# Transformer layer: linear attention, causal softmax attention and a routed expert layer

A Trainium2 kernel in raw Bass, and a series of changes to it. Each change is traced through the code, then its result is given.

The kernel handles eight batches in `run_bodies`, and in the bodies the four compute engines take their work from `order.steps`, so one step list, with `rel` naming the next, current or previous batch, fixes the program order on all four. Each of sixteen heads has main steps `M`, `S` and `V`, with projections, linear attention chunks and router work placed between them as side steps by `put`. Tensor engine fills of the kinds in `SIDE_DVE` and `SIDE_ACT` alternate between the two banks of `side_bank`: `ring` gives each fill its bank and the fill two places earlier, whose release is awaited on `s_ed` or `s_ea`. `Order.value` turns a step into the semaphore count that it reaches in a given body. After the bodies, tokens are scattered by expert, passed through the expert products and gathered back.

## The inputs

The reference program's inputs, by name, type and shape:

~~~text
L0_attn_x: float32 [8, 512, 128]
L0_attn_Wq: float32 [128, 128]
L0_attn_Wk: float32 [128, 128]
L0_attn_Wv: float32 [128, 128]
L0_attn_Wb: float32 [16, 128]
L0_attn_bb: float32 [16]
L0_attn_Wo: float32 [128, 128]
L0_attn_bo: float32 [128]
L0_attn_scale: float32 [128]
L0_ffn_g1: float32 [128]
L0_ffn_g2: float32 [128]
L0_ffn_wq: float32 [128, 1024]
L0_ffn_wk: float32 [128, 256]
L0_ffn_wv: float32 [128, 256]
L0_ffn_wo: float32 [1024, 128]
L0_ffn_router_w: float32 [128, 8]
L0_ffn_router_b: float32 [8]
L0_ffn_w1: float32 [8, 128, 256]
L0_ffn_w2: float32 [8, 128, 256]
L0_ffn_w3: float32 [8, 256, 128]
~~~

## The kernel

This version passes the check below. Parts that the changes do not touch are left out, as marked.

~~~python
import concourse.bass as bass
from concourse import mybir
from contextlib import ExitStack
F32 = mybir.dt.float32
F32R = mybir.dt.float32r
I32 = mybir.dt.int32
BF16 = mybir.dt.bfloat16
U32 = mybir.dt.uint32
ALU = mybir.AluOpType
ACT = mybir.ActivationFunctionType
AX = mybir.AxisListType
B, T, D = 8, 512, 128
P = 128
NT = T // P
LH, LD = 16, 8
LV = LD + 1
HQ, HKV, HD = 16, 4, 64
G = HQ // HKV
E, HID = 8, 256
CAP = (B * T) // 8
SG = 4
NS = -(-(B * NT + E - 1) // SG) * SG
NG = NS // SG
EPS = 1e-6
LN_EPS = 1e-5
CONST = [("ident", P), ("mask_qk", P), ("mask_kq", P), ("upto", P), ("ones", P), ("quad", G),
         ("diag", LH * LV), ("iota", E), ("less", E), ("steps", B * NT), ("tiles", NS),
         ("cos_l", T), ("sin_l", T), ("cos_s", T), ("sin_s", T)]
COFF = {}
_at = 0
for _n, _w in CONST:
    COFF[_n] = (_at, _w)
    _at += _w
NCONST = _at
ROWS = [("bb", LH), ("bo", D), ("scale", D), ("g2", D), ("router_b", E)]
ROFF = {}
_at = 0
for _n, _w in ROWS:
    ROFF[_n] = (_at, _w)
    _at += _w
NROWS = _at
def body_steps():
    side = {n: [] for n in range(HQ)}
    def put(n, at, *steps):
        side[n] += [(at, st) for st in steps]
    def project(n, at, kind, rel, i):
        put(n, at, (kind, rel, (i, 0)))
        put(n, at + 1, (kind, rel, (i, 1)))
        put(n, at + 2, (kind + "H", rel, i))
        put(n, at + 4, (kind + "L", rel, i))
    for n, rel, i in [(1, -1, 7)] + [(2 * i + 3, 0, i) for i in range(7)]:
        for part in range(NT):
            put(n, part + 1, ("RC", rel, (i, part)))
        put(n, NT + 1, ("RM", rel, i))
    project(0, 0, "Q", 0, 6)
    project(0, 2, "K", 0, 3)
    project(0, 4, "Q", 0, 7)
    put(0, 9, ("VP", 0, 0), ("VP", 0, 1))
    put(0, 1, ("WO", -1, 6))
    put(1, 9, ("WO", -1, 7))
    put(2, 1, ("H1", -1, 0))
    put(2, 3, ("H1R", -1, 0), ("XR", 0, 0))
    put(2, 4, ("LN", 1, 0))
    put(2, 6, ("LNR", 1, 0), ("LM", 1, 0))
    put(3, 0, ("LMR", 1, 0))
    put(3, 1, ("XN", 1, 0))
    put(3, 2, ("XG", 1, 0))
    put(3, 4, ("XH", 1, 0))
    put(3, 6, ("XL", 1, 0), ("XF", -1, 0))
    put(3, 7, ("BL", 1, 0))
    put(4, 1, ("BX", 1, 0))
    project(4, 0, "Q", 1, 0)
    project(4, 2, "K", 1, 0)
    put(4, 6, ("BE", 1, 0), ("LG", -1, 0))
    put(4, 8, ("G2", -1, 0))
    for i in range(HQ // 2 - 2):
        put(2 * i + 4, 1, ("WO", 0, i))
    put(5, 1, ("LP", 1, 0))
    put(5, 2, ("LP", 1, 1))
    put(5, 4, ("EE", 1, 0))
    put(5, 5, ("LP", 1, 2))
    put(5, 6, ("LP", 1, 3))
    put(6, 1, ("EE", 1, 1), ("DX", -1, 0))
    project(6, 0, "Q", 1, 1)
    put(6, 3, ("PC", -1, 0))
    put(6, 5, ("P2", -1, 0))
    put(7, 1, ("LE", 1, 0), ("LE", 1, 1))
    put(7, 2, ("LB", 1, 0))
    put(7, 4, ("LB", 1, 1))
    put(7, 5, ("LV", 1, 0), ("LQ", 1, 0))
    project(8, 0, "Q", 1, 2)
    project(8, 2, "K", 1, 1)
    put(8, 7, ("RK", -1, 0))
    put(9, 6, ("R2", -1, 0))
    project(10, 0, "Q", 1, 3)
    for n, at, c in ((9, 1, 0), (11, 1, 1), (13, 1, 2), (14, 3, 3)):
        put(n - 1, 6, ("CQ", 1, c))
        put(n, at, ("CK", 1, c))
        for q in range(4):
            put(n, at + 1 + q, ("CS", 1, (c, q)))
        put(n + 1, 1, ("CO", 1, c))
        put(n + 1, 2, ("CU", 1, c))
    project(12, 0, "Q", 1, 4)
    project(12, 2, "K", 1, 2)
    project(14, 0, "Q", 1, 5)
    put(14, 6, ("YC", 0, 0))
    put(15, 3, ("LT", 1, 0))
    put(15, 5, ("LY", 1, 0))
    put(15, 8, ("LYR", 1, 0))
    steps = []
    for n in range(HQ):
        m, r = (n + 4, 0) if n + 4 < HQ else (n + 4 - HQ, 1)
        main = [("M", r, (m, 0)), ("S", 0, (n, 0)), ("M", r, (m, 1)), ("S", 0, (n, 1)), ("M", r, (m, 2)),
                ("S", 0, (n, 2)), ("M", r, (m, 3)), ("V", 0, n - 1) if n else ("V", -1, HQ - 1)]
        for at, st in enumerate(main):
            steps += [x for a, x in side[n] if a == at]
            steps.append(st)
        steps += [x for a, x in side[n] if a > len(main) - 1]
        if n % G == G - 1:
            steps.append(("T", 0, (n + 1) // G) if n + 1 < HQ else ("T", 1, 0))
    return steps
SIDE_DVE = ("Q", "K", "XN", "XG", "BL", "LP", "LB", "CS", "CO", "CU", "LY", "LG", "PC", "RK")
SIDE_ACT = ("T", "VP", "LV", "CK", "LT", "XF")
COUNTED = {
    "fill": SIDE_DVE + SIDE_ACT, "ed": SIDE_DVE, "ea": SIDE_ACT, "sc": ("M",), "mx": ("M",),
    "ex": ("S",), "p": ("S",), "pv": ("V",), "o": ("V",), "rec": ("RC",), "nrm": ("RM",), "wo": ("WO",),
    "hi": ("XN", "XH", "QH", "KH"), "xl": ("XL",), "rot": ("QH", "KH"), "low": ("QL", "KL"),
    "var": ("LN", "LM", "H1", "LY"), "rstd": ("LN", "LM", "H1", "LY"), "norm": ("LNR", "LMR"),
    "xf": ("H1R",), "res": ("XR",), "elu": ("EE",), "eluexp": ("EE",), "lphi": ("LE",), "zbe": ("BX",),
    "beta": ("BE",), "lin": ("LQ",), "qm": ("CQ",), "st": ("CU",), "ylp": ("YC",), "la": ("LYR",),
    "oh": ("G2",), "share": ("RK",), "top": ("LG",), "dif": ("DX",), "dexp": ("DX",), "pick": ("P2",), "rk": ("R2",),
}
class Order:
    def __init__(self):
        full = body_steps()
        self.steps, self.at, self.total = {}, {}, {}
        for b in (-1, 0, 1, B - 1, B):
            mine = [st for st in full if 0 <= b + st[1] < B]
            self.steps[b] = mine
            self.at[b], self.total[b] = {}, {}
# ... lines 141 to 147 left out
    def base(self, b, body, name):
        t = {k: v[name] for k, v in self.total.items()}
        if body == -1:
            return 0
        if body == 0:
            return t[-1]
        if body == 1:
            return b * t[1] + (t[-1] + t[0] - t[1])
        done = t[-1] + t[0] + (B - 2) * t[1]
        return done if body == B - 1 else done + t[B - 1]
    def value(self, b, body, name, kind, rel, i):
        own = self.at[body].get((name, kind, rel, i))
        if own is not None:
            return self.base(b, body, name) + own
        before = {0: (-1,), 1: (0, 1), B - 1: (1,), B: (B - 1,), -1: ()}[body]
        back = [self.total[q][name] - self.at[q][name, kind, rel + 1, i] for q in before
                if (name, kind, rel + 1, i) in self.at[q]]
        if not back:
            return None
        assert len(back) == len(before), (name, kind, rel, i)
        return self.base(b, body, name) - min(back)
    def last(self, body, name, steps):
        b = 2 if body == 1 else body
        counts = [(self.value(b, body, name, *st), st) for st in steps if st is not None and st[0] in COUNTED[name]]
        counts = [c for c in counts if c[0] is not None]
        return max(counts, key=lambda c: c[0])[1] if counts else None
    def ring(self, body):
        fills = {b: [st for st in self.steps[b] if st[0] in SIDE_DVE + SIDE_ACT] for b in self.steps}
        assert len(fills[1]) % 2 == 0, {b: len(f) for b, f in fills.items()}
        before = {0: -1, 1: 1, B - 1: 1, B: B - 1}.get(body)
        start = self.base(1, body, "fill") % 2 if body != 1 else (len(fills[-1]) + len(fills[0])) % 2
        lead = [(k, r - 1, i) for k, r, i in fills[before][-2:]] if before is not None else [None, None]
        both = lead + fills[body]
        return {st: ((start + n) % 2, both[n]) for n, st in enumerate(fills[body])}
def attention_kernel(nc, x, w_lin, w_lout, w_att, w_out, w_up, w_down, w_router, g1, rows, consts, out):
    ctx = ExitStack()
    with ctx:
        def sb(name, shape, dt=F32):
            return ctx.enter_context(nc.sbuf_tensor(name, shape, dt))
        def sem(name):
            return ctx.enter_context(nc.semaphore(name))
# ... lines 189 to 194 left out
        def const(name):
            a, w = COFF[name]
            return c_all[:, a:a + w]
        def row(name):
            a, w = ROFF[name]
            return rows_sb[:, a:a + w]
# ... lines 201 to 203 left out
        def pick_row(n, r):
            return ident_r[0:n, r:r + 1].to_broadcast([n, P])
        NW = 2 * HQ * HD + 4 * HKV * HD + HKV * HD
# ... lines 207 to 250 left out
        NPT = P * (NT * (NT + 1) // 2)
# ... lines 252 to 293 left out
        sorted_x = nc.dram_tensor("sorted_x", (NS * P, D), F32).ap()
        sorted_y = nc.dram_tensor("sorted_y", (NS * P, D), F32).ap()
        partial = nc.dram_tensor("partial", (B, P, NT * D), F32).ap()
        bank = [ctx.enter_context(nc.psum_tensor(f"bank{i}", [P, 512], F32)) for i in range(8)]
# ... lines 298 to 352 left out
        s_wexp = sem("s_wexp")
        s_xs = sem("s_xs")
        s_xst = sem("s_xst")
        s_xstc = sem("s_xstc")
        s_eup = sem("s_eup")
        s_ehc = sem("s_ehc")
        s_ehp = sem("s_ehp")
        s_ehg = sem("s_ehg")
        s_eht = sem("s_eht")
        s_ehtc = sem("s_ehtc")
        s_ey = sem("s_ey")
        s_ys = sem("s_ys")
        s_yst = sem("s_yst")
        s_ysfree = sem("s_ysfree")
        s_yg = [sem("s_yg0"), sem("s_yg1")]
        s_pin = sem("s_pin")
        s_fin = sem("s_fin")
        s_done = sem("s_done")
        block = ctx.enter_context(nc.Block())
        xv = x.rearrange("b (n p) d -> b p n d", p=P)
        sxv = sorted_x.rearrange("(i k p) d -> i p k d", k=SG, p=P)
        syv = sorted_y.rearrange("(i k p) d -> i p k d", k=SG, p=P)
        ov = out.rearrange("b (n p) d -> b p n d", p=P)
        NLOAD = 8
        CHAIN = 65
        order = Order()
        WQ, WQX, WK, WKX, WV = 0, 1024, 2048, 2560, 3072
        POFF = [sum(T - P * i for i in range(j)) for j in range(NT)]
        PIECES = [[0], [1], [2, 3]]
        PROJ = ["Q0", "K0", "Q1", "Q2", "K1", "Q3", "Q4", "K2", "Q5", "Q6", "K3", "Q7"]
        score_bank, exp_bank, out_bank, wo_bank, side_bank = bank[0:2], bank[2:4], bank[4], bank[5], bank[6:8]
        def bcast(ap, n):
            return ap.unsqueeze(2).to_broadcast([ap.shape[0], ap.shape[1], n])
        def tile(ap, n):
            return ap[:, n * P:(n + 1) * P]
        def when(eng, semaphore, value):
            if value is not None:
                eng.wait_ge(semaphore, value)
        def before(step, n, per_batch):
            k = step - n
            return (0, k) if k >= 0 else (-1, k + per_batch)
        def run_bodies(eng, body):
            body(-1, -1)
            body(0, 0)
            with eng.Fori(1, B - 1) as b:
                body(b, 1)
            body(B - 1, B - 1)
            body(B, B)
        @block.sync
        def _(sp):
            sp.dma_start(xt[:, :, :], xv[0]).then_inc(s_x, 16)
            sp.dma_start(c_all[:, :], consts).then_inc(s_load, 16)
            sp.dma_start(wlin[:, :], w_lin).then_inc(s_load, 16)
            sp.dma_start(watt[:, :], w_att).then_inc(s_load, 16)
# ... lines 407 to 459 left out
        ROOTS = {"LN": (2, 3), "LM": (4, 5), "H1": (6, 7), "LY": (8, 9)}
        @block.gpsimd
        def _(pool):
# ... lines 463 to 469 left out
            def body(b, which):
                for kind, rel, i in order.steps[which]:
                    if kind in ROOTS:
                        pool.wait_ge(s_var, order.value(b, which, "var", kind, rel, i))
                        a, o = ROOTS[kind]
                        nc.gpsimd.tensor_tensor(st[:, o, :], st[:, a, :], half[:, :], ALU.pow).then_inc(s_rstd, 1)
            run_bodies(pool, body)
            pool.wait_ge(s_zero, 16 * (NS // SG))
# ... lines 478 to 480 left out
                pool.indirect_dma_start(sorted_x[:, :], bass.IndirectOffsetOnAxis(ap=slot[:, t:t + 1], axis=0),
                                        xf_all[:, t, :], None).then_inc(s_scat, 16)
            pool.wait_ge(s_yst, 16 * (NS // SG))
            for i in range(B):
                if i >= 2:
                    pool.wait_ge(s_fin, i - 1)
                for n in range(NT):
                    t = i * NT + n
                    pool.indirect_dma_start(yg[i % 2][:, n, :], None, sorted_y[:, :],
                                            bass.IndirectOffsetOnAxis(ap=slot[:, t:t + 1], axis=0))\
                        .then_inc(s_yg[i % 2], 16)
        @block.tensor
        def _(pe):
            pe.wait_ge(s_const, 1)
            pe.wait_ge(s_load, 16 * NLOAD)
            def split_product(out_, lh, ll, rh, rl):
                nc.tensor.matmul(out_, lh, rh, start=True, stop=False)
                nc.tensor.matmul(out_, lh, rl, start=False, stop=False)
                return nc.tensor.matmul(out_, ll, rh, start=False, stop=True)
            def body(b, which):
                ring = order.ring(which)
                def at(name, kind, rel, i):
                    return order.value(b, which, name, kind, rel, i)
                for kind, rel, i in order.steps[which]:
                    if (kind, rel, i) in ring:
                        k, old = ring[kind, rel, i]
                        bk = side_bank[k]
                        by_dve = {"BL": ("XN", rel, 0), "LT": ("CO", rel, NT - 1)}.get(kind)
                        by_act = {"CO": ("LV", rel, 0), "CU": ("CK", rel, i), "LY": ("LT", rel, 0),
                                  "LG": ("XF", rel, 0)}.get(kind)
                        read = order.last(which, "ed", [by_dve, old])
                        if read is not None:
                            pe.wait_ge(s_ed, at("ed", *read))
                        read = order.last(which, "ea", [by_act, old])
                        if read is not None:
                            pe.wait_ge(s_ea, at("ea", *read))
                    if kind == "M":
                        n, qt = i
                        r, k = before(n * NT + qt, 2, HQ * NT)
                        when(pe, s_mx, at("mx", "M", rel + r, (k // NT, k % NT)))
                        if qt == 0:
                            parts = [("QL", rel, n // 2), ("KL", rel, n // G)]
                            pe.wait_ge(s_low, at("low", *order.last(which, "low", parts)))
                        w = (qt + 1) * P
                        bk = score_bank[qt % 2]
                        nc.tensor.matmul(bk[:, 0:w], tile(qs[:, n, :], qt), kh[:, n // G, 0:w], start=True, stop=False)
                        nc.tensor.matmul(bk[:, w - P:w], ident_b, mask_qk_b, start=False, stop=True).then_inc(s_sc, 1)
                    elif kind == "T":
                        pe.wait_ge(s_mx, at("mx", "M", rel, (i * G + G - 1, NT - 1)))
                        for qt in range(NT):
                            last = nc.tensor.transpose(tile(bk[0:G, :], qt), negm[:, i % 2, qt, :], const("ident"))
                        last.then_inc(s_fill, 1)
                    elif kind == "S":
                        n, piece = i
                        h = n // G
                        if n % G == 0 and piece == 0:
                            pe.wait_ge(s_ea, at("ea", "T", rel, h))
                        r, k = before(n * 3 + piece, 2, HQ * 3)
                        when(pe, s_p, at("p", "S", rel + r, (k // 3, k % 3)))
# ... lines 540 to 549 left out
                    elif kind == "V":
                        pe.wait_ge(s_p, at("p", "S", rel, (i, 2)))
                        if i == 0:
                            pe.wait_ge(s_ea, at("ea", "VP", rel, 1))
                        r, k = before(i, 1, HQ)
                        when(pe, s_o, at("o", "V", rel + r, k))
# ... lines 556 to 569 left out
                    elif kind in ("XN", "XG"):
                        pe.wait_ge(s_norm, at("norm", {"XN": "LNR", "XG": "LMR"}[kind], rel, 0))
                        src = {"XN": xn, "XG": xg}[kind]
                        for n in range(NT):
                            last = nc.tensor.transpose(tile(bk, n), src[:, n, :], const("ident"))
                        last.then_inc(s_fill, 1)
                    elif kind == "BL":
                        for n in range(NT):
                            last = split_product(bk[:, n * LH:(n + 1) * LH], tile(xn_h, n), tile(xn_l, n),
                                                 wlin_h[:, 5 * D:], wlin_l[:, 5 * D:])
                        last.then_inc(s_fill, 1)
                    elif kind == "LP":
                        w = slice(i * D, (i + 1) * D)
                        split_product(bk[:, :], wlin_h[:, w], wlin_l[:, w], xn_h[:, :], xn_l[:, :]).then_inc(s_fill, 1)
                    elif kind == "LV":
                        for n in range(NT):
                            last = split_product(tile(bk, n), tile(xn_h, n), tile(xn_l, n),
                                                 wlin_h[:, 4 * D:5 * D], wlin_l[:, 4 * D:5 * D])
                        last.then_inc(s_fill, 1)
                    elif kind == "VP":
                        for k in range(2):
                            n = 2 * i + k
                            last = split_product(bk[:, k * 256:(k + 1) * 256], tile(xg_h, n), tile(xg_l, n),
                                                 watt_h[:, WV:WV + 256], watt_l[:, WV:WV + 256])
                        last.then_inc(s_fill, 1)
                    elif kind in ("Q", "K"):
                        pe.wait_ge(s_xl, at("xl", "XL", rel, 0))
                        k, x_ = i
                        o = {"Q": (WQ, WQX), "K": (WK, WKX)}[kind][x_] + k * P
                        split_product(bk[:, :], watt_h[:, o:o + P], watt_l[:, o:o + P], xg_h[:, :], xg_l[:, :])\
                            .then_inc(s_fill, 1)
                    elif kind == "LB":
                        pe.wait_ge(s_beta, at("beta", "BE", rel, 0))
                        for n in range(NT):
                            last = nc.tensor.matmul(tile(bk, n), bet[i][:, n, :, :].rearrange("p h d -> p (h d)"),
                                                    const("ident"), start=True, stop=True)
                        last.then_inc(s_fill, 1)
                    elif kind == "CK":
                        pe.wait_ge(s_lin, at("lin", "LQ", rel, 0))
                        nc.tensor.transpose(bk[:, 0:P], tile(kl, i), const("ident")).then_inc(s_fill, 1)
                    elif kind == "CS":
                        c, q = i
                        pe.wait_ge(s_qm, at("qm", "CQ", rel, c))
                        r = slice(32 * q, 32 * q + 32)
                        nc.tensor.matmul(bk[:, :], kl[r, c * P:(c + 1) * P],
                                         qm[r, c % 2, :, :].rearrange("p g t -> p (g t)"),
                                         start=True, stop=True).then_inc(s_fill, 1)
                    elif kind == "CO":
                        if i >= 1:
                            pe.wait_ge(s_st, at("st", "CU", rel, i - 1))
                        nc.tensor.matmul(bk[:, 0:LH * LV], tile(ql, i), state[:, :], start=True, stop=False,
                                         skip_group_check=True)
                        pe.wait_ge(s_ed, at("ed", "CS", rel, (i, 3)))
                        for hd in range(LH):
                            last = nc.tensor.matmul(bk[:, hd * LV:(hd + 1) * LV], am[:, hd, :],
                                                    v9[:, i, hd, :], start=False, stop=True, skip_group_check=True)
                        last.then_inc(s_fill, 1)
                    elif kind == "CU":
                        nc.tensor.matmul(bk[:, 0:LH * LV], kt[:, :], v9[:, i, :, :].rearrange("p h e -> p (h e)"),
                                         start=True, stop=True).then_inc(s_fill, 1)
                    elif kind == "LT":
                        for n in range(NT):
                            last = nc.tensor.transpose(tile(bk, n), at_l[:, n, :], const("ident"))
                        last.then_inc(s_fill, 1)
                    elif kind == "LY":
                        for n in range(NT):
                            last = nc.tensor.matmul(tile(bk, n), tile(atT, n), wlout[:, :], start=True, stop=True)
                        last.then_inc(s_fill, 1)
                    elif kind == "XF":
                        pe.wait_ge(s_xf, at("xf", "H1R", rel, 0))
                        for n in range(NT):
                            last = nc.tensor.transpose(tile(bk, n), xf[:, n, :], const("ident"))
                        last.then_inc(s_fill, 1)
                    elif kind == "LG":
                        for n in range(NT):
                            last = nc.tensor.matmul(bk[:, n * E:(n + 1) * E], tile(xfT, n), wrt[:, :],
                                                    start=True, stop=True)
                        last.then_inc(s_fill, 1)
                    elif kind == "PC":
                        pe.wait_ge(s_oh, at("oh", "G2", rel, 0))
                        for n in range(NT):
                            dst = bk[:, n * 2 * E:(n + 1) * 2 * E]
                            nc.tensor.matmul(dst, const("upto"), oh[:, n, :, :].rearrange("p k e -> p (k e)"),
                                             start=True, stop=False)
                            last = nc.tensor.matmul(dst, const("ones"), ohc[:, n, :, :].rearrange("p k e -> p (k e)"),
                                                    start=False, stop=True)
                        last.then_inc(s_fill, 1)
                    elif kind == "RK":
                        pe.wait_ge(s_pick, at("pick", "P2", rel, 0))
                        for n in range(NT):
                            dst = bk[:, n * E:(n + 1) * E]
                            nc.tensor.matmul(dst, const("upto"), pick[:, n, :], start=True, stop=False)
                            last = nc.tensor.matmul(dst, const("ones"), pickc[:, n, :], start=False, stop=True)
                        last.then_inc(s_fill, 1)
            run_bodies(pe, body)
            pe.nop().then_inc(s_pe_end, 1)
            pe.wait_ge(s_act_end, 1)
            pe.wait_ge(s_dve_end, 1)
            nc.tensor.matmul(bank[0][:, 0:E], const("ones"), pcarry[:, :], start=True, stop=True).then_inc(s_tot, 1)
            pe.wait_ge(s_wexp, 32)
            pe.wait_ge(s_expert, 1)
            def turn_tokens(i):
                pe.wait_ge(s_xs, 16 * i + 16)
                for k in range(SG):
                    last = nc.tensor.transpose(tile(bank[0], k), xs[:, k, :], const("ident"))
                last.then_inc(s_xst, 1)
            def factors(i):
                pe.wait_ge(s_xstc, i + 1)
                for k in range(SG):
                    e = pe.value_load(expert[0:1, bass.ds(i * SG + k, 1)], min_val=0, max_val=E - 1)
                    nc.tensor.matmul(bank[1 + k][:, :], xsT[:, k, :],
                                     wup[:, bass.ds(e, 1), :].rearrange("p e n -> p (e n)"),
                                     start=True, stop=True).then_inc(s_eup, 1)
            def turn_hidden(i):
                for k in range(SG):
                    pe.wait_ge(s_ehg, i * SG + k + 1)
                    for c in range(2):
                        last = nc.tensor.transpose(bank[5 + k // 2][:, (k % 2) * HID + c * P:(k % 2) * HID + (c + 1) * P],
                                                   ehg[:, k, c * P:(c + 1) * P], const("ident"))
                    if k % 2 == 1:
                        last.then_inc(s_eht, 1)
            def outputs(i):
                for k in range(SG):
                    e = pe.value_load(expert[0:1, bass.ds(i * SG + k, 1)], min_val=0, max_val=E - 1)
                    pe.wait_ge(s_ehtc, i * 2 + k // 2 + 1)
                    for c in range(2):
                        o = (k % 2) * HID + c * P
                        last = nc.tensor.matmul(tile(bank[7], k), eht[k // 2][:, o:o + P],
                                                wdown[:, bass.ds(e, 1), c, :].rearrange("p e n -> p (e n)"),
                                                start=(c == 0), stop=(c == 1))
                last.then_inc(s_ey, 1)
# ... lines 701 to 711 left out
        def _(act):
# ... lines 713 to 715 left out
            def body(b, which):
                ring = order.ring(which)
                def at(name, kind, rel, i):
                    return order.value(b, which, name, kind, rel, i)
                def empty(dst, src, step):
                    act.wait_ge(s_fill, at("fill", *step))
                    nc.scalar.activation(dst, src, ACT.Copy).then_inc(s_ea, 1)
                for step in order.steps[which]:
                    kind, rel, i = step
# ... lines 725 to 757 left out
                    elif kind == "XF":
                        act.wait_ge(s_fill, at("fill", *step))
                        nc.scalar.activation(xfT[:, :], bk[:, :], ACT.Copy)
                        nc.scalar.activation(xf_all[:, bass.ds(b * NT - NT, NT), :], xf[:, :, :], ACT.Copy)\
                            .then_inc(s_ea, 1)
                    elif kind == "XN":
                        act.wait_ge(s_fill, at("fill", *step))
                        nc.scalar.activation(xn_h[:, :], bk[:, :], ACT.Copy).then_inc(s_hi, 1)
                    elif kind == "XH":
                        act.wait_ge(s_ed, at("ed", "XG", rel, 0))
                        nc.scalar.activation(xg_h[:, :], xgt[:, :], ACT.Copy).then_inc(s_hi, 1)
                    elif kind == "KH":
                        act.wait_ge(s_rot, at("rot", *step))
                        nc.scalar.activation(kh[:, i, :], rot[:, PROJ.index(f"K{i}") % 2, :], ACT.Copy).then_inc(s_hi, 1)
                    elif kind == "QH":
                        act.wait_ge(s_rot, at("rot", *step))
# ... lines 774 to 776 left out
                    elif kind == "BX":
                        act.wait_ge(s_ed, at("ed", "BL", rel, 0))
                        nc.scalar.activation(zb[:, 1], zb[:, 0], ACT.Exp, scale=-1.0).then_inc(s_zbe, 1)
                    elif kind == "EE":
# ... lines 781 to 787 left out
            def tokens(i):
                act.wait_ge(s_xst, i + 1)
                nc.scalar.activation(xsT[:, :, :], bank[0][:, :].rearrange("p (k t) -> p k t", k=SG), ACT.Copy)\
                    .then_inc(s_xstc, 1)
            def gelus(i):
                for k in range(SG):
                    act.wait_ge(s_eup, i * SG + k + 1)
                    nc.scalar.activation(ehc[:, k, :], bank[1 + k][:, 0:HID], ACT.Copy).then_inc(s_ehc, 1)
                for k in range(SG):
                    act.wait_ge(s_ehp, i * SG + k + 1)
                    nc.scalar.activation(ehg[:, k, :], ehp[:, k, :], ACT.Gelu).then_inc(s_ehg, 1)
            def keep_outputs(i):
                act.wait_ge(s_ey, i + 1)
                act.wait_ge(s_ysfree, i + 1)
                nc.scalar.activation(ys[:, :, :], bank[7][:, :].rearrange("p (k d) -> p k d", k=SG), ACT.Copy)\
                    .then_inc(s_ys, 1)
# ... lines 804 to 811 left out
        def _(dve):
            v = nc.vector
            links = [0]
            def setup(ins):
                links[0] += 1
                ins.then_inc(s_setup, 1)
                dve.wait_ge(s_setup, links[0])
# ... lines 819 to 829 left out
            def body(b, which):
# ... lines 831 to 833 left out
                def at(name, kind, rel, i):
                    return order.value(b, which, name, kind, rel, i)
                def link(ins):
                    count[0] += 1
                    ins.then_inc(s_chain, 1)
                    dve.wait_ge(s_chain, base + count[0])
                def filled(step):
                    dve.wait_ge(s_fill, at("fill", *step))
                def emptied(ins, step):
                    ins.then_inc(s_ed, 1)
                    dve.wait_ge(s_ed, at("ed", *step))
                def mean_square(src, step, eps):
                    link(v.tensor_tensor(sq[:, :, :], src, src, ALU.mult))
                    link(v.tensor_reduce(st[:, 0, :], sq[:, :, :], AX.X, ALU.add))
                    v.tensor_scalar(st[:, ROOTS[step[0]][0], :], st[:, 0, :], 1.0 / D, eps, ALU.mult, ALU.add)\
                        .then_inc(s_var, 1)
                    return s_var, at("var", *step)
                def root(of, rel, i):
                    dve.wait_ge(s_rstd, at("rstd", of, rel, i))
                    return bcast(st[:, ROOTS[of][1], :], D)
# ... lines 854 to 858 left out
                for step in order.steps[which]:
                    kind, rel, i = step
                    bk = side_bank[ring[step][0]] if step in ring else None
                    if kind == "M":
# ... lines 863 to 868 left out
                        v.tensor_reduce(negm[:, h % 2, qt, n % G:n % G + 1], score_bank[qt % 2][:, 0:(qt + 1) * P],
                                        AX.X, ALU.max, negate=True).then_inc(s_mx, 1)
                        continue
                    if kind in ("RC", "RM", "LNR", "LMR", "H1R", "LYR", "G2", "P2", "R2", "H1", "XR", "LN", "LM", "XN", "XG", "XL", "BL", "BE", "LP", "LE", "LB", "LQ", "CQ",
# ... lines 873 to 893 left out
                    elif kind == "LMR":
                        v.tensor_tensor(xg[:, :, :], xn[:, :, :], root("LM", rel, i), ALU.mult).then_inc(s_norm, 1)
                        own = (s_norm, at("norm", *step))
                    elif kind == "XR":
                        v.tensor_copy(xres[:, :, :], xn[:, :, :]).then_inc(s_res, 1)
                        own = (s_res, at("res", *step))
                    elif kind == "XN":
                        filled(step)
                        dve.wait_ge(s_hi, at("hi", *step))
                        v.tensor_tensor(xn_l[:, :], bk[:, :], xn_h[:, :], ALU.subtract).then_inc(s_ed, 1)
                        own = (s_ed, at("ed", *step))
                    elif kind == "XG":
                        filled(step)
                        v.tensor_scalar(xgt[:, :], bk[:, :], g1_sb[:, :], None, ALU.mult).then_inc(s_ed, 1)
                        own = (s_ed, at("ed", *step))
                    elif kind == "XL":
                        dve.wait_ge(s_hi, at("hi", "XH", rel, 0))
                        v.tensor_tensor(xg_l[:, :], xgt[:, :], xg_h[:, :], ALU.subtract).then_inc(s_xl, 1)
                        own = (s_xl, at("xl", *step))
                    elif kind == "BL":
                        filled(step)
                        v.tensor_tensor(zb[:, 0], bk[:, 0:NT * LH].rearrange("p (n h) -> p n h", n=NT),
                                        row("bb").unsqueeze(1).to_broadcast([P, NT, LH]), ALU.add).then_inc(s_ed, 1)
                        own = (s_ed, at("ed", *step))
                    elif kind == "BE":
                        dve.wait_ge(s_zbe, at("zbe", "BX", rel, 0))
                        link(v.tensor_scalar(zb[:, 2], zb[:, 1], 1.0, None, ALU.add))
                        link(v.reciprocal(zb[:, 3], zb[:, 2]))
# ... lines 922 to 927 left out
                    elif kind == "LP":
                        filled(step)
                        k = i // 2
                        if i % 2 == 0:
                            v.tensor_tensor(r_a[:, k, :], bk[:, :], const("cos_l"), ALU.mult).then_inc(s_ed, 1)
                            own = (s_ed, at("ed", *step))
                        else:
# ... lines 935 to 943 left out
                    elif kind == "LB":
                        filled(step)
                        for c in range(NT):
                            t = slice(c * P, (c + 1) * P)
                            last = v.tensor_tensor_scan(dec[:, i, t], bk[:, t], const("ones"), 1.0, ALU.mult, ALU.mult)
                        last.then_inc(s_ed, 1)
                        own = (s_ed, at("ed", *step))
                    elif kind == "LQ":
                        v.tensor_tensor(ql[:, :], ql[:, :], dec[:, 0, :], ALU.mult)
                        v.tensor_tensor(kl[:, :], kl[:, :], dec[:, 1, :], ALU.mult)
                        v.memset(state[:, :], 0.0).then_inc(s_lin, 1)
                        own = (s_lin, at("lin", *step))
                    elif kind == "CQ":
# ... lines 957 to 961 left out
                    elif kind == "CS":
                        filled(step)
                        c, q = i
                        v.tensor_tensor(am[:, 4 * q:4 * q + 4, :], bk[:, :].rearrange("p (g t) -> p g t", g=4),
                                        const("upto").unsqueeze(1).to_broadcast([P, G, P]), ALU.mult).then_inc(s_ed, 1)
                        own = (s_ed, at("ed", *step))
                    elif kind == "CO":
# ... lines 969 to 973 left out
                        v.tensor_tensor(at_l[:, i, :].rearrange("p (h d) -> p h d", h=LH), acc[:, :, 0:LD],
                                        bcast(rden_l[:, :], LD), ALU.mult).then_inc(s_ed, 1)
                        own = (s_ed, at("ed", *step))
                    elif kind == "CU":
# ... lines 978 to 980 left out
                        v.tensor_scalar(state[:, :], stt[:, :], dec[:, 0, (i + 1) * P - 1:(i + 1) * P], None, ALU.mult)\
                            .then_inc(s_st, 1)
                        own = (s_st, at("st", *step))
                    elif kind == "YC":
# ... lines 985 to 1001 left out
                    elif kind == "H1":
                        dve.wait_ge(s_wo, at("wo", "WO", rel, HQ // 2 - 1))
                        link(v.tensor_tensor(h1[:, :, :], xres[:, :, :],
                                             wo_bank[:, :].rearrange("p (n d) -> p n d", n=NT), ALU.add))
# ... lines 1006 to 1011 left out
                    elif kind in ("Q", "K"):
# ... lines 1013 to 1015 left out
                        if x_ == 0:
                            v.tensor_tensor(rot[:, r, :], bk[:, :], const("cos_s"), ALU.mult).then_inc(s_ed, 1)
                            own = (s_ed, at("ed", *step))
                        else:
# ... lines 1020 to 1058 left out
                    if kind == "PC":
                        filled(step)
                        cnt = bk[:, 0:NT * 2 * E].rearrange("p (n k e) -> p n k e", n=NT, k=2)
                        link(v.tensor_copy(pos[:, :, 0, :], cnt[:, :, 0, :]))
                        v.tensor_tensor(pos[:, :, 1, :], cnt[:, :, 1, :], pos[:, :, 0, :], ALU.add).then_inc(s_ed, 1)
                        own = (s_ed, at("ed", *step))
                    elif kind == "P2":
# ... lines 1066 to 1135 left out
            def products(i):
                for k in range(SG):
                    dve.wait_ge(s_ehc, i * SG + k + 1)
                    v.tensor_tensor(ehp[:, k, :], bank[1 + k][:, HID:2 * HID], ehc[:, k, :], ALU.mult).then_inc(s_ehp, 1)
            def turned_hidden(i):
                for k in range(SG // 2):
                    dve.wait_ge(s_eht, i * 2 + k + 1)
                    v.tensor_copy(eht[k], bank[5 + k][:, :]).then_inc(s_ehtc, 1)
# ... lines 1144 to 1154 left out
def _rope(width, t):
    import numpy as np
    inv = (1.0 / (np.float32(10000.0) ** (np.arange(0, width, 2, dtype=np.float32) / np.float32(width))))
    ang = np.arange(t, dtype=np.float32)[:, None] * inv.astype(np.float32)[None, :]
    ang = np.concatenate([ang, ang], axis=1)
    sign = np.concatenate([-np.ones(width // 2), np.ones(width // 2)]).astype(np.float32)
    cos, sin = np.cos(ang), np.sin(ang) * sign
    return np.tile(cos.T, (P // width, 1)), np.tile(sin.T, (P // width, 1))
def constants():
# ... lines 1164 to 1173 left out
    c["iota"] = np.tile(np.arange(E), (P, 1))
    c["less"] = c["iota"] - E
    c["steps"] = np.tile(np.arange(B * NT) * P, (P, 1))
    c["tiles"] = np.tile(np.arange(NS), (P, 1))
# ... lines 1178 to 1180 left out
def kernel(**inputs):
# ... lines 1182 to 1185 left out
    def exchanged(w, width):
        w = w.reshape(w.shape[0], -1, 2, width // 2)
        return w[:, :, ::-1, :].reshape(w.shape[0], -1)
# ... lines 1189 to 1196 left out
    arrays = {
        "x": g["L0_attn_x"], "w_lin": w_lin, "w_lout": g["L0_attn_Wo"].T, "w_att": w_att, "w_out": w_out,
        "w_up": w_up, "w_down": g["L0_ffn_w3"], "w_router": g["L0_ffn_router_w"],
        "g1": g["L0_ffn_g1"].reshape(D, 1), "rows": np.tile(rows[None, :], (P, 1)), "consts": constants(),
# ... lines 1201 to 1203 left out
    args = [nc.dram_tensor(k, v.shape, mybir.dt.from_np(v.dtype), kind="ExternalInput").ap() for k, v in arrays.items()]
    args.append(nc.dram_tensor("out", (B, T, D), F32, kind="ExternalOutput").ap())
# ... lines 1206 to 1208 left out
~~~

## The check

Each version is built for the chip and then run in the instruction-level simulator with its race detector on. The run must end, and the outputs must be finite and agree with the reference within bounds. A version can fail by a data race (a PSUM bank conflict among them), a semaphore race, a deadlock, NaN or inf, wrong values, a read of memory that it has not written, or a refusal by the build. The simulator fills memory that was never written with NaN and refuses most reads of bytes that still belong to an earlier tile.

## Change 1, to the kernel above

This one passes the check and is taken as given; later changes start from it.

~~~diff
--- before.py
+++ after.py
@@ -52,29 +52,27 @@
         for part in range(NT):
             put(n, part + 1, ("RC", rel, (i, part)))
         put(n, NT + 1, ("RM", rel, i))
+    put(0, 2, ("WO", -1, 6))
     project(0, 0, "Q", 0, 6)
-    project(0, 2, "K", 0, 3)
-    project(0, 4, "Q", 0, 7)
+    project(0, 3, "K", 0, 3)
     put(0, 9, ("VP", 0, 0), ("VP", 0, 1))
-    put(0, 1, ("WO", -1, 6))
+    project(1, 0, "Q", 0, 7)
     put(1, 9, ("WO", -1, 7))
     put(2, 1, ("H1", -1, 0))
     put(2, 3, ("H1R", -1, 0), ("XR", 0, 0))
     put(2, 4, ("LN", 1, 0))
-    put(2, 6, ("LNR", 1, 0), ("LM", 1, 0))
-    put(3, 0, ("LMR", 1, 0))
-    put(3, 1, ("XN", 1, 0))
-    put(3, 2, ("XG", 1, 0))
-    put(3, 4, ("XH", 1, 0))
-    put(3, 6, ("XL", 1, 0), ("XF", -1, 0))
-    put(3, 7, ("BL", 1, 0))
-    put(4, 1, ("BX", 1, 0))
-    project(4, 0, "Q", 1, 0)
-    project(4, 2, "K", 1, 0)
-    put(4, 6, ("BE", 1, 0), ("LG", -1, 0))
-    put(4, 8, ("G2", -1, 0))
+    put(3, 0, ("LNR", 1, 0), ("LM", 1, 0))
+    put(3, 2, ("XF", -1, 0))
+    put(3, 4, ("LMR", 1, 0), ("XN", 1, 0))
+    put(3, 7, ("XG", 1, 0))
+    put(4, 0, ("XH", 1, 0))
+    put(4, 1, ("XL", 1, 0), ("BL", 1, 0))
+    put(4, 3, ("LG", -1, 0), ("BX", 1, 0))
+    put(4, 5, ("G2", -1, 0))
+    project(4, 4, "Q", 1, 0)
+    put(4, 8, ("BE", 1, 0))
     for i in range(HQ // 2 - 2):
-        put(2 * i + 4, 1, ("WO", 0, i))
+        put(2 * i + 4, 2, ("WO", 0, i))
     put(5, 1, ("LP", 1, 0))
     put(5, 2, ("LP", 1, 1))
     put(5, 4, ("EE", 1, 0))
@@ -82,31 +80,37 @@
     put(5, 6, ("LP", 1, 3))
     put(6, 1, ("EE", 1, 1), ("DX", -1, 0))
     project(6, 0, "Q", 1, 1)
-    put(6, 3, ("PC", -1, 0))
-    put(6, 5, ("P2", -1, 0))
+    project(6, 2, "K", 1, 0)
+    put(6, 4, ("PC", -1, 0))
+    put(6, 6, ("P2", -1, 0))
     put(7, 1, ("LE", 1, 0), ("LE", 1, 1))
     put(7, 2, ("LB", 1, 0))
     put(7, 4, ("LB", 1, 1))
     put(7, 5, ("LV", 1, 0), ("LQ", 1, 0))
     project(8, 0, "Q", 1, 2)
-    project(8, 2, "K", 1, 1)
-    put(8, 7, ("RK", -1, 0))
-    put(9, 6, ("R2", -1, 0))
+    put(8, 3, ("RK", -1, 0))
+    put(8, 7, ("R2", -1, 0))
+    project(9, 6, "K", 1, 1)
     project(10, 0, "Q", 1, 3)
-    for n, at, c in ((9, 1, 0), (11, 1, 1), (13, 1, 2), (14, 3, 3)):
-        put(n - 1, 6, ("CQ", 1, c))
-        put(n, at, ("CK", 1, c))
+    project(12, 0, "Q", 1, 4)
+    project(13, 6, "K", 1, 2)
+    project(14, 0, "Q", 1, 5)
+    put(14, 7, ("YC", 0, 0))
+    for c in range(NT):
+        n = 8 + 2 * c
+        put(n - 1, 2 if c else 7, ("CQ", 1, c))
+        if c < NT - 1:
+            put(n, 1, ("CK", 1, c))
         for q in range(4):
-            put(n, at + 1 + q, ("CS", 1, (c, q)))
-        put(n + 1, 1, ("CO", 1, c))
-        put(n + 1, 2, ("CU", 1, c))
-    project(12, 0, "Q", 1, 4)
-    project(12, 2, "K", 1, 2)
-    project(14, 0, "Q", 1, 5)
-    put(14, 6, ("YC", 0, 0))
-    put(15, 3, ("LT", 1, 0))
-    put(15, 5, ("LY", 1, 0))
-    put(15, 8, ("LYR", 1, 0))
+            put(n, 1 + 2 * q, ("CS", 1, (c, q)))
+        for q in range(3):
+            put(n + 1, q, ("CP", 1, (c, q)))
+        put(n + 1, 3, ("CO", 1, c))
+        if c < NT - 1:
+            put(n + 1, 5, ("CU", 1, c))
+    put(15, 5, ("LT", 1, 0))
+    put(15, 7, ("LY", 1, 0))
+    put(15, 9, ("LYR", 1, 0))
     steps = []
     for n in range(HQ):
         m, r = (n + 4, 0) if n + 4 < HQ else (n + 4 - HQ, 1)
@@ -374,7 +378,7 @@
         syv = sorted_y.rearrange("(i k p) d -> i p k d", k=SG, p=P)
         ov = out.rearrange("b (n p) d -> b p n d", p=P)
         NLOAD = 8
-        CHAIN = 65
+        CHAIN = 64
         order = Order()
         WQ, WQX, WK, WKX, WV = 0, 1024, 2048, 2560, 3072
         POFF = [sum(T - P * i for i in range(j)) for j in range(NT)]
@@ -502,11 +506,13 @@
                 def at(name, kind, rel, i):
                     return order.value(b, which, name, kind, rel, i)
                 for kind, rel, i in order.steps[which]:
-                    if (kind, rel, i) in ring:
-                        k, old = ring[kind, rel, i]
+                    if kind == "CP" or (kind, rel, i) in ring:
+                        k, old = ring["CO", rel, i[0]] if kind == "CP" else ring[kind, rel, i]
                         bk = side_bank[k]
+                        if kind == "CO" or (kind == "CP" and i[1] > 0):
+                            old = None
                         by_dve = {"BL": ("XN", rel, 0), "LT": ("CO", rel, NT - 1)}.get(kind)
-                        by_act = {"CO": ("LV", rel, 0), "CU": ("CK", rel, i), "LY": ("LT", rel, 0),
+                        by_act = {"CU": ("CK", rel, i), "LY": ("LT", rel, 0),
                                   "LG": ("XF", rel, 0)}.get(kind)
                         read = order.last(which, "ed", [by_dve, old])
                         if read is not None:
@@ -614,16 +620,20 @@
                         nc.tensor.matmul(bk[:, :], kl[r, c * P:(c + 1) * P],
                                          qm[r, c % 2, :, :].rearrange("p g t -> p (g t)"),
                                          start=True, stop=True).then_inc(s_fill, 1)
-                    elif kind == "CO":
-                        if i >= 1:
-                            pe.wait_ge(s_st, at("st", "CU", rel, i - 1))
-                        nc.tensor.matmul(bk[:, 0:LH * LV], tile(ql, i), state[:, :], start=True, stop=False,
-                                         skip_group_check=True)
-                        pe.wait_ge(s_ed, at("ed", "CS", rel, (i, 3)))
-                        for hd in range(LH):
+                    elif kind in ("CP", "CO"):
+                        c, q = i if kind == "CP" else (i, 3)
+                        if q == 0:
+                            if c >= 1:
+                                pe.wait_ge(s_st, at("st", "CU", rel, c - 1))
+                            nc.tensor.matmul(bk[:, 0:LH * LV], tile(ql, c), state[:, :], start=True, stop=False,
+                                             skip_group_check=True)
+                            pe.wait_ge(s_ea, at("ea", "LV", rel, 0))
+                        pe.wait_ge(s_ed, at("ed", "CS", rel, (c, q)))
+                        for hd in range(4 * q, 4 * q + 4):
                             last = nc.tensor.matmul(bk[:, hd * LV:(hd + 1) * LV], am[:, hd, :],
-                                                    v9[:, i, hd, :], start=False, stop=True, skip_group_check=True)
-                        last.then_inc(s_fill, 1)
+                                                    v9[:, c, hd, :], start=False, stop=True, skip_group_check=True)
+                        if kind == "CO":
+                            last.then_inc(s_fill, 1)
                     elif kind == "CU":
                         nc.tensor.matmul(bk[:, 0:LH * LV], kt[:, :], v9[:, i, :, :].rearrange("p h e -> p (h e)"),
                                          start=True, stop=True).then_inc(s_fill, 1)
~~~

## Change 2, on top of change 1

~~~diff
--- before.py
+++ after.py
@@ -90,27 +90,25 @@
     project(8, 0, "Q", 1, 2)
     put(8, 3, ("RK", -1, 0))
     put(8, 7, ("R2", -1, 0))
-    project(9, 6, "K", 1, 1)
-    project(10, 0, "Q", 1, 3)
-    project(12, 0, "Q", 1, 4)
-    project(13, 6, "K", 1, 2)
+    project(10, 0, "K", 1, 1)
+    project(10, 3, "Q", 1, 3)
+    project(12, 0, "K", 1, 2)
+    project(12, 3, "Q", 1, 4)
     project(14, 0, "Q", 1, 5)
     put(14, 7, ("YC", 0, 0))
     for c in range(NT):
         n = 8 + 2 * c
-        put(n - 1, 2 if c else 7, ("CQ", 1, c))
+        put(n - 1, 7, ("CQ", 1, c))
         if c < NT - 1:
             put(n, 1, ("CK", 1, c))
         for q in range(4):
             put(n, 1 + 2 * q, ("CS", 1, (c, q)))
-        for q in range(3):
-            put(n + 1, q, ("CP", 1, (c, q)))
-        put(n + 1, 3, ("CO", 1, c))
+        put(n + 1, 1, ("CO", 1, c))
         if c < NT - 1:
-            put(n + 1, 5, ("CU", 1, c))
-    put(15, 5, ("LT", 1, 0))
-    put(15, 7, ("LY", 1, 0))
-    put(15, 9, ("LYR", 1, 0))
+            put(n + 1, 3, ("CU", 1, c))
+    put(15, 4, ("LT", 1, 0))
+    put(15, 6, ("LY", 1, 0))
+    put(15, 8, ("LYR", 1, 0))
     steps = []
     for n in range(HQ):
         m, r = (n + 4, 0) if n + 4 < HQ else (n + 4 - HQ, 1)
@@ -383,7 +381,7 @@
         WQ, WQX, WK, WKX, WV = 0, 1024, 2048, 2560, 3072
         POFF = [sum(T - P * i for i in range(j)) for j in range(NT)]
         PIECES = [[0], [1], [2, 3]]
-        PROJ = ["Q0", "K0", "Q1", "Q2", "K1", "Q3", "Q4", "K2", "Q5", "Q6", "K3", "Q7"]
+        PROJ = ["Q0", "Q1", "K0", "Q2", "K1", "Q3", "K2", "Q4", "Q5", "Q6", "K3", "Q7"]
         score_bank, exp_bank, out_bank, wo_bank, side_bank = bank[0:2], bank[2:4], bank[4], bank[5], bank[6:8]
         def bcast(ap, n):
             return ap.unsqueeze(2).to_broadcast([ap.shape[0], ap.shape[1], n])
@@ -506,13 +504,11 @@
                 def at(name, kind, rel, i):
                     return order.value(b, which, name, kind, rel, i)
                 for kind, rel, i in order.steps[which]:
-                    if kind == "CP" or (kind, rel, i) in ring:
-                        k, old = ring["CO", rel, i[0]] if kind == "CP" else ring[kind, rel, i]
+                    if (kind, rel, i) in ring:
+                        k, old = ring[kind, rel, i]
                         bk = side_bank[k]
-                        if kind == "CO" or (kind == "CP" and i[1] > 0):
-                            old = None
                         by_dve = {"BL": ("XN", rel, 0), "LT": ("CO", rel, NT - 1)}.get(kind)
-                        by_act = {"CU": ("CK", rel, i), "LY": ("LT", rel, 0),
+                        by_act = {"CO": ("LV", rel, 0), "CU": ("CK", rel, i), "LY": ("LT", rel, 0),
                                   "LG": ("XF", rel, 0)}.get(kind)
                         read = order.last(which, "ed", [by_dve, old])
                         if read is not None:
@@ -620,20 +616,16 @@
                         nc.tensor.matmul(bk[:, :], kl[r, c * P:(c + 1) * P],
                                          qm[r, c % 2, :, :].rearrange("p g t -> p (g t)"),
                                          start=True, stop=True).then_inc(s_fill, 1)
-                    elif kind in ("CP", "CO"):
-                        c, q = i if kind == "CP" else (i, 3)
-                        if q == 0:
-                            if c >= 1:
-                                pe.wait_ge(s_st, at("st", "CU", rel, c - 1))
-                            nc.tensor.matmul(bk[:, 0:LH * LV], tile(ql, c), state[:, :], start=True, stop=False,
-                                             skip_group_check=True)
-                            pe.wait_ge(s_ea, at("ea", "LV", rel, 0))
-                        pe.wait_ge(s_ed, at("ed", "CS", rel, (c, q)))
-                        for hd in range(4 * q, 4 * q + 4):
+                    elif kind == "CO":
+                        if i >= 1:
+                            pe.wait_ge(s_st, at("st", "CU", rel, i - 1))
+                        nc.tensor.matmul(bk[:, 0:LH * LV], tile(ql, i), state[:, :], start=True, stop=False,
+                                         skip_group_check=True)
+                        pe.wait_ge(s_ed, at("ed", "CS", rel, (i, 3)))
+                        for hd in range(LH):
                             last = nc.tensor.matmul(bk[:, hd * LV:(hd + 1) * LV], am[:, hd, :],
-                                                    v9[:, c, hd, :], start=False, stop=True, skip_group_check=True)
-                        if kind == "CO":
-                            last.then_inc(s_fill, 1)
+                                                    v9[:, i, hd, :], start=False, stop=True, skip_group_check=True)
+                        last.then_inc(s_fill, 1)
                     elif kind == "CU":
                         nc.tensor.matmul(bk[:, 0:LH * LV], kt[:, :], v9[:, i, :, :].rearrange("p h e -> p (h e)"),
                                          start=True, stop=True).then_inc(s_fill, 1)
~~~

The change folds the `CP` pieces back into one `CO` step, moves the `CQ`, `CO`, `CU`, `LT`, `LY` and `LYR` steps and the `K1`, `K2`, `Q3` and `Q4` projections, and reorders `PROJ` to match. Two things are to be checked: whether projections overlapping in time get different slots of `rot`, and whether `CO` waits for `v9`, `am`, `state` and its `side_bank` entry before using them.

In the new `PROJ`, the even indices, slot 0, are `Q0`, `K0`, `K1`, `K2`, `Q5`, `K3`; the odd ones are `Q1`, `Q2`, `Q3`, `Q4`, `Q6`, `Q7`. Written as head.at from first fill to `L` step, the overlapping pairs are `Q6` 0.0–0.4 with `K3` 0.3–0.7, `Q1` 6.0–6.4 with `K0` 6.2–6.6, `K1` 10.0–10.4 with `Q3` 10.3–10.7, and `K2` 12.0–12.4 with `Q4` 12.3–12.7. Each pair is one odd and one even index. Within a slot nothing overlaps: slot 0 goes on from `K2` at 12.4 to `Q5` at 14.0, and slot 1 from `Q3` at 10.7 to `Q4` at 12.3.

The two fills before `CO` of chunk c are `CS` (c, 2) and (c, 3), so `old` is (c, 2) and its `s_ed` count is awaited. `by_act` adds `LV` on `s_ea` for `v9`. The wait on `CS` (c, 3) precedes the `am` products. For c of 1 or more, `s_st` covers `state`; for c = 0, `CK` at 8.1 has already waited on `s_lin`, which the `memset` of `state` increments.

Verdict: it passes the check.

Result: the version passed the check.

## Change 3, on top of change 1

~~~diff
--- before.py
+++ after.py
@@ -52,11 +52,11 @@
         for part in range(NT):
             put(n, part + 1, ("RC", rel, (i, part)))
         put(n, NT + 1, ("RM", rel, i))
-    put(0, 2, ("WO", -1, 6))
     project(0, 0, "Q", 0, 6)
-    project(0, 3, "K", 0, 3)
+    project(0, 2, "K", 0, 3)
+    project(0, 4, "Q", 0, 7)
     put(0, 9, ("VP", 0, 0), ("VP", 0, 1))
-    project(1, 0, "Q", 0, 7)
+    put(0, 1, ("WO", -1, 6))
     put(1, 9, ("WO", -1, 7))
     put(2, 1, ("H1", -1, 0))
     put(2, 3, ("H1R", -1, 0), ("XR", 0, 0))
@@ -383,7 +383,7 @@
         WQ, WQX, WK, WKX, WV = 0, 1024, 2048, 2560, 3072
         POFF = [sum(T - P * i for i in range(j)) for j in range(NT)]
         PIECES = [[0], [1], [2, 3]]
-        PROJ = ["Q0", "K0", "Q1", "Q2", "K1", "Q3", "Q4", "K2", "Q5", "Q6", "K3", "Q7"]
+        PROJ = ["Q0", "Q1", "K0", "Q2", "K1", "Q3", "Q4", "K2", "Q5", "Q6", "K3", "Q7"]
         score_bank, exp_bank, out_bank, wo_bank, side_bank = bank[0:2], bank[2:4], bank[4], bank[5], bank[6:8]
         def bcast(ap, n):
             return ap.unsqueeze(2).to_broadcast([ap.shape[0], ap.shape[1], n])
~~~

The change puts the `K3` and `Q7` projections and `WO` 6 back at their earlier positions in head 0, and swaps `K0` and `Q1` in `PROJ`. Two things are to be checked: whether `QL` of `Q6` has read its slot of `rot` before `Q7` writes that slot, and whether the slots of `Q0`, `Q1` and `K0` under the new `PROJ` are each released before reuse.

`Q6` and `Q7` have indices 9 and 11 in `PROJ`, so both use slot 1 of `rot`. `project(0, 0, "Q", 0, 6)` puts `QL` 6 at `at` 4 of head 0, and `project(0, 4, "Q", 0, 7)` puts `Q` (7, 0) at the same `at`. The list is built by `[x for a, x in side[n] if a == at]`, which keeps the order of the `put` calls. Position 4 therefore holds `QL` 6, `KH` 3, `Q` (7, 0), and the tensor, scalar and vector engines walk that list. The old value is consumed ahead of the new write. `K3`, index 10, sits in slot 0 from 0.2 to 0.6.

`Q0`, `Q1` and `K0` now have indices 0, 1 and 2, hence slots 0, 1 and 0. `Q0` runs 4.4–4.8, after `KL` 3 at 0.6. `Q1` runs 6.0–6.4, after `QL` 7 at 0.8. `K0` runs 6.2–6.6, after `QL` 0 at 4.8, and shares time only with `Q1` in the other slot. The next holders, `Q2` in slot 1 at 8.0 and `K1` in slot 0 at 9.6, start after both have closed.

Verdict: it passes the check.

Result: the version passed the check.

## Change 4, on top of change 1

~~~diff
--- before.py
+++ after.py
@@ -383,7 +383,7 @@
         WQ, WQX, WK, WKX, WV = 0, 1024, 2048, 2560, 3072
         POFF = [sum(T - P * i for i in range(j)) for j in range(NT)]
         PIECES = [[0], [1], [2, 3]]
-        PROJ = ["Q0", "K0", "Q1", "Q2", "K1", "Q3", "Q4", "K2", "Q5", "Q6", "K3", "Q7"]
+        PROJ = ["Q0", "Q1", "K0", "Q2", "K1", "Q3", "Q4", "K2", "Q5", "Q6", "K3", "Q7"]
         score_bank, exp_bank, out_bank, wo_bank, side_bank = bank[0:2], bank[2:4], bank[4], bank[5], bank[6:8]
         def bcast(ap, n):
             return ap.unsqueeze(2).to_broadcast([ap.shape[0], ap.shape[1], n])
~~~

The change swaps `K0` and `Q1` in the list `PROJ`, whose index parity selects the slot of `rot` for a projection, and leaves the order of steps alone. Two things are to be checked: whether `Q1` and `K0`, whose steps overlap in head 6, hold different slots of `rot`, and whether the previous holder of each slot has passed its `QL` or `KL` step before the slot is rewritten.

In the new list `Q1` has index 1 and `K0` index 2, so `Q1` uses slot 1 of `rot` and `K0` slot 0; the other ten indices keep their parity. `project(6, 0, "Q", 1, 1)` spans 6.0 to 6.4 (head, then `at`) from first fill to `QL`, and `project(6, 2, "K", 1, 0)` spans 6.2 to 6.6. They overlap from 6.2 to 6.4 with one slot each. The `KH` step on the scalar engine finds its slot with `PROJ.index(f"K{i}") % 2`, so it follows `K0` to slot 0.

Slot 0 was last held by `Q0`, index 0, whose `project(4, 4, "Q", 1, 0)` ends with `QL` at 4.8, ahead of `K0` at 6.2. Slot 1 was last held by `Q7`, index 11, whose `QL` is at 1.4, ahead of `Q1` at 6.0. On the other side, `Q2`, index 3, enters slot 1 at 8.0, after `QL` of `Q1` at 6.4, and `K1`, index 4, enters slot 0 at 9.6, after `KL` of `K0` at 6.6. The tensor, scalar and vector engines walk `order.steps[which]` in this order, so no live slot is overwritten.

Verdict: it passes the check.

Result: the version passed the check.
